# Moving the overflow-row weighting in the sparse hop loop from the vector engine to the scalar engine

A Trainium2 kernel in raw Bass, reviewed for correctness before it was run.

## The reference

~~~python
import numpy as np
import jax
import jax.numpy as jnp
def _softmax(x, axis=-1):
    return jax.nn.softmax(x, axis=axis)
def _gelu(x):
    return jax.nn.gelu(x, approximate=True)
def _silu(x):
    return jax.nn.silu(x)
def _sigmoid(x):
    return jax.nn.sigmoid(x)
def _layernorm(x, axis=-1, eps=1e-05):
    m = jnp.mean(x, axis=axis, keepdims=True)
    v = jnp.var(x, axis=axis, keepdims=True)
    return (x - m) / jnp.sqrt(v + eps)
def _scatter_add(tgt, idx, src, axis=0):
    return tgt.at[idx].add(src)
def _segment_sum(src, seg, n):
    return jax.ops.segment_sum(src, seg, n)
kernel_name = 'mk_gnn_resnorm_d4_gnn_r8_edce85'
def setup_inputs(seed: int=0):
    np.random.seed(seed)
    _w = jnp.asarray
    def _rec_inputs():
        import jax
        import jax.numpy as jnp
        _gk = jax.random.key(seed)
        x = -0.0001006 + 1 * jax.random.normal(jax.random.fold_in(_gk, 1), (12500, 48), jnp.float32)
        src = jax.random.randint(jax.random.fold_in(_gk, 2), (200000,), 0, 12500, jnp.int32)
        dst = jax.random.randint(jax.random.fold_in(_gk, 3), (200000,), 0, 12500, jnp.int32)
        _o = jnp.argsort(dst, stable=True)
        src = src[_o]
        dst = dst[_o]
        edge_attr_16 = 0.000196303 + 1.00016 * jax.random.normal(jax.random.fold_in(_gk, 12), (200000, 16), jnp.float32)
        edge_weight = jax.random.uniform(jax.random.fold_in(_gk, 14), (200000,), jnp.float32, 0.0, 1)
        return (x, src, dst, edge_attr_16, edge_weight)
    x, src, dst, edge_attr_16, edge_weight = _rec_inputs()
    def _L0_gnn_setup():
        import jax, jax.numpy as jnp
        import numpy as np
        K = 10
        ALPHA = 0.1
        N_NODES = 12500
        N_EDGES = 200000
        D_FEAT = 48
        key = jax.random.key(seed)
        k1, k2, k3, k4 = jax.random.split(key, 4)
        feat = jax.random.normal(k1, (N_NODES, D_FEAT), dtype=jnp.float32)
        edge_weight = jax.random.uniform(k2, (N_EDGES,), dtype=jnp.float32)
        src = jax.random.randint(k3, (N_EDGES,), 0, N_NODES, dtype=jnp.int32)
        dst = jax.random.randint(k4, (N_EDGES,), 0, N_NODES, dtype=jnp.int32)
        return {'feat': feat, 'edge_weight': edge_weight, 'src': src, 'dst': dst}
    _L0_gnn_all = _L0_gnn_setup()
    _L0_gnn_in = {k: v for k, v in _L0_gnn_all.items() if k in ()}
    del _L0_gnn_all
    def _L1_gnn_setup():
        import jax, jax.numpy as jnp
        import numpy as np
        N_NODES = 12500
        N_EDGES = 200000
        N_FEAT = 48
        N_EDGE_FEAT = 16
        HIDDEN = 128
        key = jax.random.key(seed)
        ks = jax.random.split(key, 8)
        tot = 2 * N_FEAT + N_EDGE_FEAT
        s1 = 1.0 / np.sqrt(tot)
        s2 = 1.0 / np.sqrt(HIDDEN)
        return {'x': jax.random.normal(ks[0], (N_NODES, N_FEAT), dtype=jnp.float32), 'edge_index': jax.random.randint(ks[1], (2, N_EDGES), 0, N_NODES, dtype=jnp.int64), 'edge_feat': jax.random.normal(ks[2], (N_EDGES, N_EDGE_FEAT), dtype=jnp.float32), 'W1': jax.random.normal(ks[3], (tot, HIDDEN), dtype=jnp.float32) * s1, 'b1': jnp.zeros((HIDDEN,), dtype=jnp.float32), 'W2': jax.random.normal(ks[4], (HIDDEN, HIDDEN), dtype=jnp.float32) * s2, 'b2': jnp.zeros((HIDDEN,), dtype=jnp.float32), 'W3': jax.random.normal(ks[5], (HIDDEN, N_FEAT), dtype=jnp.float32) * s2, 'b3': jnp.zeros((N_FEAT,), dtype=jnp.float32)}
    _L1_gnn_all = _L1_gnn_setup()
    _L1_gnn_in = {k: v for k, v in _L1_gnn_all.items() if k in ('W1', 'b1', 'W2', 'b2', 'W3', 'b3')}
    del _L1_gnn_all
    def _L2_gnn_setup():
        import jax, jax.numpy as jnp
        import numpy as np
        N_NODES = 6250
        N_EDGES = 200000
        D_IN = 48
        D_OUT = 48
        key = jax.random.key(seed)
        k1, k2, k3, k4 = jax.random.split(key, 4)
        features = jax.random.normal(k1, (N_NODES, D_IN), dtype=jnp.float32)
        src = jax.random.randint(k2, (N_EDGES,), 0, N_NODES, dtype=jnp.int64)
        dst = jax.random.randint(k3, (N_EDGES,), 0, N_NODES, dtype=jnp.int64)
        std = np.sqrt(2.0 / (D_IN + D_OUT))
        W = jax.random.normal(k4, (D_OUT, D_IN), dtype=jnp.float32) * std
        b = jnp.zeros((D_OUT,), dtype=jnp.float32)
        return {'features': features, 'src': src, 'dst': dst, 'W': W, 'b': b}
    _L2_gnn_all = _L2_gnn_setup()
    _L2_gnn_in = {k: v for k, v in _L2_gnn_all.items() if k in ('W', 'b')}
    del _L2_gnn_all
    def _L3_gnn_setup():
        import jax, jax.numpy as jnp
        import numpy as np
        N_NODES = 12500
        N_EDGES = 200000
        IN_CH = 48
        OUT_CH = 48
        BN_EPS = 1e-05
        key = jax.random.key(seed)
        k1, k2, k3, k4 = jax.random.split(key, 4)
        x = jax.random.normal(k1, (N_NODES, IN_CH), dtype=jnp.float32)
        edge_index = jax.random.randint(k2, (2, N_EDGES), 0, N_NODES, dtype=jnp.int32)
        W = jax.random.normal(k3, (IN_CH, OUT_CH), dtype=jnp.float32) * (1.0 / np.sqrt(IN_CH))
        b = jnp.zeros((OUT_CH,), dtype=jnp.float32)
        gamma = jnp.ones((OUT_CH,), dtype=jnp.float32)
        beta = jnp.zeros((OUT_CH,), dtype=jnp.float32)
        return {'x': x, 'edge_index': edge_index, 'W': W, 'b': b, 'gamma': gamma, 'beta': beta}
    _L3_gnn_all = _L3_gnn_setup()
    _L3_gnn_in = {k: v for k, v in _L3_gnn_all.items() if k in ('W', 'b', 'gamma', 'beta')}
    del _L3_gnn_all
    return {'x': x, 'src': src, 'dst': dst, 'edge_attr_16': edge_attr_16, 'edge_weight': edge_weight, 'L1_gnn_W1': _L1_gnn_in['W1'], 'L1_gnn_b1': _L1_gnn_in['b1'], 'L1_gnn_W2': _L1_gnn_in['W2'], 'L1_gnn_b2': _L1_gnn_in['b2'], 'L1_gnn_W3': _L1_gnn_in['W3'], 'L1_gnn_b3': _L1_gnn_in['b3'], 'L2_gnn_W': _L2_gnn_in['W'], 'L2_gnn_b': _L2_gnn_in['b'], 'L3_gnn_W': _L3_gnn_in['W'], 'L3_gnn_b': _L3_gnn_in['b'], 'L3_gnn_gamma': _L3_gnn_in['gamma'], 'L3_gnn_beta': _L3_gnn_in['beta']}
def reference(x, src, dst, edge_attr_16, edge_weight, L1_gnn_W1, L1_gnn_b1, L1_gnn_W2, L1_gnn_b2, L1_gnn_W3, L1_gnn_b3, L2_gnn_W, L2_gnn_b, L3_gnn_W, L3_gnn_b, L3_gnn_gamma, L3_gnn_beta):
    import jax
    import jax.numpy as jnp
    def _L0_gnn_ref(feat, edge_weight, src, dst):
        import jax, jax.numpy as jnp
        import numpy as np
        K = 10
        ALPHA = 0.1
        N_NODES = 12500
        N_EDGES = 200000
        D_FEAT = 48
        n = feat.shape[0]
        feat_0 = feat
        def step(f, _):
            msg = f[src] * edge_weight[:, None]
            agg = jax.ops.segment_sum(msg, dst, num_segments=n)
            f = (1.0 - ALPHA) * agg + ALPHA * feat_0
            return (f, None)
        out, _ = jax.lax.scan(step, feat, None, length=K)
        return out
    def _L1_gnn_ref(x, edge_index, edge_feat, W1, b1, W2, b2, W3, b3):
        import jax, jax.numpy as jnp
        import numpy as np
        N_NODES = 12500
        N_EDGES = 200000
        N_FEAT = 48
        N_EDGE_FEAT = 16
        HIDDEN = 128
        source = edge_index[0]
        target = edge_index[1]
        edge = jnp.concatenate([x[source], x[target], edge_feat], axis=-1)
        h = jax.nn.relu(edge @ W1 + b1)
        h = jax.nn.relu(h @ W2 + b2)
        message = h @ W3 + b3
        n = x.shape[0]
        msum = jax.ops.segment_sum(message, target, num_segments=n)
        cnt = jax.ops.segment_sum(jnp.ones((target.shape[0],), dtype=x.dtype), target, num_segments=n)
        update = msum / jnp.maximum(cnt, 1.0)[:, None]
        return x + update
    def _L2_gnn_ref(features, src, dst, W, b):
        import jax, jax.numpy as jnp
        import numpy as np
        N_NODES = 6250
        N_EDGES = 200000
        D_IN = 48
        D_OUT = 48
        n = features.shape[0]
        ones = jnp.ones(src.shape[0], dtype=features.dtype)
        out_deg = jax.ops.segment_sum(ones, src, num_segments=n)
        in_deg = jax.ops.segment_sum(ones, dst, num_segments=n)
        ci = jax.lax.rsqrt(jnp.maximum(out_deg, 1.0))
        cj = jax.lax.rsqrt(jnp.maximum(in_deg, 1.0))
        msg = features[src] * ci[src][:, None]
        agg = jax.ops.segment_sum(msg, dst, num_segments=n) * cj[:, None]
        h = jnp.where(in_deg[:, None] > 0, agg, features)
        out = jax.nn.relu(h @ W.T + b)
        return out
    def _L3_gnn_ref(x, edge_index, W, b, gamma, beta):
        import jax, jax.numpy as jnp
        import numpy as np
        N_NODES = 12500
        N_EDGES = 200000
        IN_CH = 48
        OUT_CH = 48
        BN_EPS = 1e-05
        N = x.shape[0]
        loops = jnp.arange(N, dtype=edge_index.dtype)
        src = jnp.concatenate([edge_index[0], loops])
        dst = jnp.concatenate([edge_index[1], loops])
        deg = jax.ops.segment_sum(jnp.ones_like(dst, dtype=x.dtype), dst, num_segments=N)
        dinv = jax.lax.rsqrt(deg)
        norm = dinv[src] * dinv[dst]
        h = x @ W
        msg = h[src] * norm[:, None]
        agg = jax.ops.segment_sum(msg, dst, num_segments=N) + b
        mean = jnp.mean(agg, axis=0)
        var = jnp.mean(jnp.square(agg - mean), axis=0)
        y = (agg - mean) * jax.lax.rsqrt(var + BN_EPS) * gamma + beta
        return jax.nn.relu(y)
    edge_index = jnp.stack([src, dst])
    x = _layernorm(x + _L0_gnn_ref(x, edge_weight, src, dst), axis=-1)
    x = _layernorm(x + _L1_gnn_ref(x, edge_index, edge_attr_16, L1_gnn_W1, L1_gnn_b1, L1_gnn_W2, L1_gnn_b2, L1_gnn_W3, L1_gnn_b3), axis=-1)
    x = _layernorm(x + _L2_gnn_ref(x, src, dst, L2_gnn_W, L2_gnn_b), axis=-1)
    x = _layernorm(x + _L3_gnn_ref(x, edge_index, L3_gnn_W, L3_gnn_b, L3_gnn_gamma, L3_gnn_beta), axis=-1)
    return x
_drawn_inputs = setup_inputs
def setup_inputs(seed=0):
    import zlib
    import numpy as np
    out = dict(_drawn_inputs(seed))
    spreads = {'L1_gnn_b1': (0.0, 0.1),
     'L1_gnn_b2': (0.0, 0.1),
     'L1_gnn_b3': (0.0, 0.1),
     'L2_gnn_b': (0.0, 0.1),
     'L3_gnn_b': (0.0, 0.1),
     'L3_gnn_gamma': (1.0, 0.2),
     'L3_gnn_beta': (0.0, 0.1)}
    factors = {}
    for name, (base, spread) in spreads.items():
        noise = np.random.default_rng([zlib.crc32(name.encode()), seed]).standard_normal(out[name].shape)
        drawn = base * np.exp(spread * noise) if base else spread * noise
        out[name] = jnp.asarray(drawn.astype(out[name].dtype))
    for name, factor in factors.items():
        out[name] = (out[name] * factor).astype(out[name].dtype)
    return out
~~~

## The kernel before

This version passed the check below.

Parts that the change does not touch are left out, as marked.

~~~python
from contextlib import ExitStack
import concourse.bass as bass
from concourse import mybir
P = 128
TILES = 8
SLOTS = 4
GROUP = P * TILES
WIN = 2 * P
F32 = mybir.dt.float32
BF16 = mybir.dt.bfloat16
FP8 = mybir.dt.float8e4
I32 = mybir.dt.int32
ALU = mybir.AluOpType
ACT = mybir.ActivationFunctionType
AX = mybir.AxisListType.X
HOPS = 10
START = 4
HC2 = 64
ALPHA = 0.1
EPS = 1e-5
CAP = 32
QB4 = P // CAP
NSRC = (18, 16, 16, 16, 16, 16)
NTILE = (18, 16, 16, 16, 16, 17)
OVR = 1
def build(nc, x, src, dst, edge_attr, edge_weight, W1, b1, W2, b2, W3, b3, L2_W, L2_b,
          L3_W, L3_b, gamma, beta, out):
    N, D = x.shape
    E = src.shape[0]
    DE = edge_attr.shape[1]
    H = W2.shape[0]
    KS = D + DE
    NB = -(-N // P)
    NFULL = N // P
    NREST = N - NFULL * P
    GFULL = E // GROUP
    EREST = E - GFULL * GROUP
    TP = EREST // TILES
    NG = -(-E // GROUP)
    NG += -NG % SLOTS
    WINDOWS = -(-NB // 2)
    HALF = TILES // 2
    HC = H + 1
    assert EREST % TILES == 0 and sum(NSRC) == NB and NB % 7 == 0
    NGRP = -(-NB // QB4)
    NSB = NB + 1
    SLOTW = NGRP * NSB
    NBATCH = len(NSRC)
    FIRST_TILE = [sum(NTILE[:b]) for b in range(NBATCH)]
    G_COLS = [n * P // 4 for n in NSRC]
    BATCH_COLS = [g + n * P // 2 for g, n in zip(G_COLS, NTILE)]
    BATCH_AT = [sum(BATCH_COLS[:b]) for b in range(NBATCH)]
    ROW_COLS = sum(BATCH_COLS)
    KEYS = 2 * NB
    ctx = ExitStack()
    with ctx:
        def sb(name, shape, dt=F32):
            return ctx.enter_context(nc.sbuf_tensor(name, shape, dt))
        def pb(name, shape, dt=F32):
            return ctx.enter_context(nc.psum_tensor(name, shape, dt))
        sems_by_name = {}
        def sem(name):
            if name not in sems_by_name:
                sems_by_name[name] = ctx.enter_context(nc.semaphore(name))
            return sems_by_name[name]
        def stage():
            held, names = ExitStack(), {}
            def local(name):
                if name not in names:
                    names[name] = held.enter_context(nc.semaphore(name))
# ... lines 71 to 73 left out
        dst_f = sb("dst_f", [P, NG + SLOTS, TILES])
        wslot = sb("wslot", [P, SLOTW])
        wgt = wslot[:, 0:(NG + 1) * TILES].rearrange("p (g k) -> p g k", k=TILES)
        base0 = sb("base0", [P, NG + 1])
        first0 = sb("first0", [P, NG + 1])
# ... lines 79 to 85 left out
        idx_ov = sb("idx_ov", [P, NGRP], I32)
        idx_now = sb("idx_now", [P, OVR], I32)
        ov_rows = sb("ov_rows", [P, OVR, D])
        xc_raw = sb("xc", [P, (NB + 1) * D])
        xc = xc_raw[:, 0:NB * D].rearrange("p (b f) -> p b f", f=D)
# ... lines 91 to 94 left out
        TMP_COLS = max(NB * D, 2 * 2 * HALF * P + 2 * HALF * P + HALF * (3 * H + 1) + 2 * P)
        A_TMP = (NB + 1) * HC
        A_HOT = A_TMP + TMP_COLS
        A_PARTS = A_HOT + SLOTS * TILES * WIN // 2
        A_MSG = A_PARTS + SLOTS * TILES * 3 * D // 2
        A_END = 30144
# ... lines 101 to 125 left out
        ones = sb("ones", [P, P])
        banks = pb("banks", [P, 8, 512])
        ps = [banks[:, 2 * i:2 * i + 2, :] for i in range(3)]
        psT, ps1, ps2 = ps[1][:, 0, :], ps[1][:, 1, :], ps[2][:, 0, :]
        degrees = banks[:, 6, 0:NB]
        table = nc.dram_tensor("node_table", (NB * P, D), F32).ap()
        table_v = table.rearrange("(p b) f -> p b f", p=P)
        in_order = nc.dram_tensor("node_rows", ((NB + 1) * P, D), F32).ap()
        gs = nc.dram_tensor("onehots", (NGRP * P, ROW_COLS), F32).ap()
# ... lines 135 to 159 left out
        with nc.Block() as block:
# ... lines 161 to 173 left out
            LOADS = 32 if TP else 16
            XLOADS = 32 if NREST else 16
# ... lines 176 to 185 left out
            def _(dve):
# ... lines 187 to 250 left out
                for g, p in ((slice(0, GFULL), P), (slice(GFULL, GFULL + 1), TP)):
                    if p and (g.stop > g.start):
                        link(nc.vector.tensor_tensor(src_hi[0:p, g, :], src_i[0:p, g, :], src_lo[0:p, g, :], ALU.subtract))
                        link(nc.vector.tensor_scalar(src_hi[0:p, g, :], src_hi[0:p, g, :], 1.0 / P, None, ALU.mult))
# ... lines 255 to 349 left out
        with nc.Block() as block:
            ranks = [banks[:, 2 * u:2 * u + 2, :] for u in range(2)]
            totals = [banks[:, 4 + u, 0:KEYS] for u in range(2)]
            @block.tensor
            def _(pe):
# ... lines 355 to 390 left out
            def _(dve):
# ... lines 392 to 399 left out
                def turn(t, last):
                    for j in range(4):
# ... lines 402 to 407 left out
                        for k in range(HALF):
                            m = nc.vector.tensor_tensor_reduce(out=picked_rank[:, k, :], in0=ranks[u][:, k // 2, k % 2 * KEYS:(k % 2 + 1) * KEYS],
                                                               in1=by_key[:, j, k, :], scale=1.0, scalar=0.0, op0=ALU.mult, op1=ALU.add,
                                                               accum_out=rank_now[:, h, u * HALF + k:u * HALF + k + 1])
                        m.then_inc(read_out, 1)
# ... lines 413 to 426 left out
        with nc.Block() as block:
            over, over_up, over_low, k_low, k_up = temp[0:5]
            per_group = banks[:, 0:4, 0:NG]
            def each_slot(v):
                return v.unsqueeze(2).broadcast_to(all_slots)
            @block.vector
            def _(dve):
# ... lines 434 to 483 left out
                dve.wait_ge(k_flag, 4)
                link(nc.vector.tensor_scalar(chk_rank[0:1, 0:1], banks[0:1, 4, 1:2], 0.5, None, ALU.is_lt))
                link(nc.vector.tensor_tensor(sweeps_i[:, 1:2], chk_rank[0:1, 0:1], sorted_ok[0:1, 0:1], ALU.mult))
            @block.tensor
            def _(pe):
# ... lines 489 to 493 left out
                pe.wait_ge(k_flag, 3)
                nc.tensor.matmul(banks[:, 4, 0:2], ones[:, :], chk_rank[:, 0:2], start=True, stop=True).then_inc(k_flag, 1)
        clear([k_step, k_flag])
        held.close()
# ... lines 498 to 501 left out
        def aggregate_block(weighted):
            TG = SLOTS
# ... lines 504 to 667 left out
        def place_slots():
            held, local = stage()
            slots = part(0, NGRP * QB4 * NSB)
            by_tile = [part(21660 + u * TILES * NSB, TILES * NSB).rearrange("p (k n) -> p k n", k=TILES) for u in range(2)]
            by_row = [part(at, TILES * CAP, BF16).rearrange("p (n k) -> p n k", k=TILES) for at in (23244, 25804)]
            rows_rep = part(26400, TILES * CAP, BF16).rearrange("p (n k) -> p n k", k=TILES)
# ... lines 674 to 678 left out
            with nc.Block() as block:
                @block.scalar
                def _(act):
                    with act.Fori(0, NG // 2) as t:
                        for u in range(2):
# ... lines 684 to 691 left out
                            for j in range(2 * HALF):
                                k, v = HALF + j // 2, j % 2
                                m = nc.scalar.activation(values[u][:, k, v, :], by_row[u][:, :, k], ACT.Copy, scale=value_now[:, u, j:j + 1])
                            m.then_inc(valued_a, 1)
                @block.vector
                def _(dve):
# ... lines 698 to 708 left out
                    def make_tiles(g, u):
                        shape = [P, TILES, NSB]
                        dve.wait_ge(summed, g + 1)
                        nc.vector.tensor_tensor(by_tile[u], iota[:, 0:NSB].unsqueeze(1).broadcast_to(shape),
                                                src_tile[:, bass.ds(g, 1), :].rearrange("p a k -> p (a k)").unsqueeze(2).broadcast_to(shape),
                                                ALU.is_equal).then_inc(tile_hot, 1)
                    def add_slots(g, u):
                        blk = dve.value_load(base_blk[0:1, bass.ds(g, 1)], min_val=0, max_val=NB - 1)
                        here = slots[:, bass.ds(blk * NSB, NSB)]
                        dve.wait_ge(summed, g + 3)
                        dve.wait_ge(placed, g + 3)
                        nc.vector.tensor_tensor(here, here, banks[:, u, 0:NSB], ALU.add).then_inc(placed, 1)
                    nc.vector.memset(slots, 0.0).then_inc(placed, 1)
                    dve.wait_ge(placed, 1)
# ... lines 723 to 745 left out
                def _(pe):
                    pe.sem_inc(summed, 2)
                    with pe.Fori(0, NG // 2) as t:
                        for u in range(2):
# ... lines 750 to 754 left out
                            for k in range(TILES):
                                m = nc.tensor.matmul(banks[:, u, 0:NSB], values[u][:, k, :, :].rearrange("p v n -> p (v n)"), by_tile[u][:, k, :],
                                                     start=k == 0, stop=k == TILES - 1)
                            m.then_inc(summed, 1)
            clear([prepared, valued_a, value_picked, free_seen, tile_hot, row_hot, valued, summed, placed])
            plane = [part(9900 + i * SLOTW, SLOTW) for i in range(4)]
            slots_v = slots.rearrange("p (d q s) -> p d q s", q=QB4, s=NSB)
            lo_key, dst_key = part(0, SLOTW), part(SLOTW, SLOTW)
            lo_b, dst_b = (part(at, SLOTW // 2 + 1, BF16)[:, 0:SLOTW] for at in (20000, 21300))
            count_rep = part(22600, P * max(NTILE) // 2, BF16).rearrange("p (e t) -> p e t", t=max(NTILE))
            moved, m_zero, d_step = local("slots_moved"), local("slots_zeroed"), local("decode_step")
            with nc.Block() as block:
                def move(eng, v):
                    n = 0
                    for q in range(QB4):
                        rows = slice(q * CAP, (q + 1) * CAP)
                        for h in range(2):
                            frm = slots_v[(v * 2 + h) * CAP:(v * 2 + h + 1) * CAP, :, :, :]
                            to = plane[v * 2 + h].rearrange("p (d s) -> p d s", s=NSB)[rows, :, :]
                            if h == 0:
                                eng.dma_start(to, frm[:, :, q, :]).then_inc(moved, 16)
# ... lines 776 to 788 left out
                def _(dve):
                    nc.vector.memset(plane[1][0:CAP, 0:NSB], 0.0).then_inc(m_zero, 1)
                    nc.vector.memset(plane[3][0:CAP, 0:NSB], 0.0).then_inc(m_zero, 1)
                    n = [0]
                    def link(ins):
# ... lines 794 to 798 left out
                    filled = plane[0]
                    link(nc.vector.tensor_tensor(wslot[:, :], plane[2], plane[3], ALU.add))
                    link(nc.vector.tensor_tensor(plane[0], plane[0], plane[1], ALU.add))
                    link(nc.vector.tensor_copy(a, plane[0]))
# ... lines 803 to 806 left out
                    link(nc.vector.tensor_scalar(filled, dst_key, 0.5, None, ALU.is_gt))
                    ov = [c.rearrange("p (d s) -> p d s", s=NSB)[:, :, NB] for c in (a, dst_n, lo_key)]
                    link(nc.vector.tensor_scalar(ov[1], ov[0], 16383, None, ALU.bitwise_and))
                    link(nc.vector.tensor_scalar(ov[1], ov[1], 7, None, ALU.arith_shift_right))
# ... lines 811 to 816 left out
                    link(nc.vector.tensor_copy(dst_b, dst_key))
                    link(nc.vector.tensor_copy(count_rep, iota_b[:, 0:P].unsqueeze(2).broadcast_to([P, P, max(NTILE)])))
            clear([moved, m_zero, d_step])
            packed = part(4950, ROW_COLS)
            hot_src = [part(25686 + u * 1152, 1152, BF16) for u in range(2)]
            turned = [banks[:, 3 * u:3 * u + 3, :].rearrange("p a n -> p (a n)").bitcast(BF16) for u in range(2)]
            src_hot, turned_done, g_kept, s_hot = (local(f"pack_{n}") for n in ("src_hot", "turned", "g_kept", "s_hot"))
            sent = [local(f"pack_sent{b}") for b in range(NBATCH)]
# ... lines 825 to 828 left out
            ACT_B = NBATCH - 1
            ACT_TILES = slice(FIRST_TILE[ACT_B], FIRST_TILE[ACT_B] + NTILE[ACT_B])
            neg_key = part(28700, NTILE[ACT_B])
            far = part(23800, NTILE[ACT_B] * P // 2, BF16)
            negated, s_far, s_hot_a = (local(f"pack_{n}") for n in ("negated", "s_far", "s_hot_a"))
            def src_tiles(b):
                return hot_src[b % 2][:, 0:NTILE[b] * P].rearrange("p (e t) -> p e t", t=NTILE[b])
            def by_tile_inner(to, keys):
                return nc.vector.tensor_tensor(to, count_rep[:, :, 0:to.shape[2]], keys.unsqueeze(1).broadcast_to(to.shape), ALU.is_equal)
# ... lines 838 to 843 left out
            with nc.Block() as block:
                @block.vector
                def _(dve):
                    nc.vector.memset(degrees, 0.0).then_inc(deg_zero, 1)
                    with dve.Fori(0, NGRP) as d:
                        for b in range(NBATCH):
                            at = bass.ds(d * NSB + FIRST_TILE[b], NTILE[b])
                            dve.wait_ge(turned_done, d * NBATCH + (b + 1))
                            if NTILE[b] > NSRC[b]:
                                nc.vector.tensor_scalar(hi_hot, iota[:, 0:NB], hi_key[:, bass.ds(d, 1)], None, ALU.is_equal)
                            by_tile_inner(src_tiles(b), lo_b[:, at]).then_inc(src_hot, 1)
# ... lines 855 to 860 left out
                def _(pe):
# ... lines 862 to 864 left out
                    with pe.Fori(0, NGRP) as d:
                        for b in range(NBATCH):
                            pe.wait_ge(src_hot, d * NBATCH + (b + 1))
                            pe.wait_ge(g_kept, d * NBATCH + (b + 1))
                            for i in range(NSRC[b]):
                                s = FIRST_TILE[b] + i
                                nc.tensor.matmul(degrees[:, s:s + 1], src_tiles(b)[:, :, i], ones_b[:, 0:1], start=False, stop=True,
                                                 skip_group_check=True)
                            if NTILE[b] > NSRC[b]:
                                nc.tensor.matmul(degrees, src_tiles(b)[:, :, NSRC[b]], hi_hot, start=False, stop=True, skip_group_check=True)
                            for i in range(NSRC[b]):
                                m = nc.tensor.transpose(turned[b % 2][:, i * P:(i + 1) * P], src_tiles(b)[:, :, i], ident_b[:, :])
                            m.then_inc(turned_done, 1)
                @block.scalar
                def _(act):
                    act.sem_inc(s_hot_a, 1)
                    with act.Fori(0, NGRP) as d:
                        act.wait_ge(s_hot_a, d + 1)
                        act.sem_inc(sent_seen, 1)
                        nc.scalar.activation(neg_key, dst_key[:, bass.ds(d * NSB + FIRST_TILE[ACT_B], NTILE[ACT_B])], ACT.Copy, scale=-1.0).then_inc(negated, 1)
                        act.wait_ge(negated, d + 1)
                        act.sem_inc(sent_seen, 1)
                        for b in range(NBATCH):
                            for i in range(b * 3, min(b * 3 + 3, NTILE[ACT_B])):
                                m = nc.scalar.activation(far[:, i * P:(i + 1) * P], iota_b[:, 0:P], ACT.Abs, bias=neg_key[:, i:i + 1])
                            m.then_inc(s_far, 1)
# ... lines 891 to 893 left out
                            g_part = packed[:, BATCH_AT[b]:BATCH_AT[b] + G_COLS[b]].bitcast(FP8)
                            for i in range(0, NSRC[b], 8):
                                n = min(8, NSRC[b] - i)
                                m = nc.scalar.copy(g_part[:, i * P:(i + n) * P], turned[b % 2][:, i * P:(i + n) * P], saturate=True)
                            m.then_inc(g_kept, 1)
                        act.wait_ge(s_far, d * NBATCH + NBATCH)
                        act.sem_inc(sent_seen, 1)
                        nc.scalar.activation(s_part(ACT_B), far, ACT.Relu, bias=1.0, scale=-1.0).then_inc(s_hot_a, 1)
                @block.sync
                def _(sp):
# ... lines 904 to 922 left out
        XCH = 7
        XBL = NB // XCH
        x_rest = part(4800, 4800)
        x_low = part(9600, 2400, BF16)
        RING_AT, MP_AT = 19776, 12000
        MT = max(NTILE)
        H_SPLIT = 2
        COPY_AFTER = 0
        mp = part(MP_AT, 3 * 3 * MT * D).rearrange("p (r c t f) -> p r c t f", r=3, c=3, t=MT)
        mp_b = part(MP_AT, 3 * 3 * MT * D, BF16).rearrange("p (r c t f two) -> p r c t f two", r=3, c=3, t=MT, two=2)
        ring = [part(RING_AT + b * max(BATCH_COLS), BATCH_COLS[b]) for b in range(NBATCH)]
        assert MP_AT + 3 * 3 * MT * D <= RING_AT and RING_AT + NBATCH * max(BATCH_COLS) <= A_END
        def spmm(x_raw, frm, again):
            held, local = stage()
            x_split = x_raw.bitcast(BF16).rearrange("p (n two) -> p n two", two=2)
            rest_split = x_rest.bitcast(BF16).rearrange("p (n two) -> p n two", two=2)
            x_taken, x_resting, x_ready, x_stored = (local(f"mul_{n}") for n in ("x_taken", "x_rest", "x_ready", "x_stored"))
            added_up, add_seen, top_seen, top_done, slot_seen, ov_seen, g_seen, ov_picked, g_done, s_done, m_done, r_done, lo_done, evac, ov_done = (
                local(f"mul_{n}") for n in ("added_up", "add_seen", "top_seen", "top_done", "slot_seen", "overflow_seen", "gather_seen", "overflow_picked", "gathered", "scattered", "weighted", "rest", "low", "evacuated", "overflow"))
            ring_in = [local(f"mul_ring_in{b}") for b in range(NBATCH)]
            ov_in = [local(f"mul_ov_in{u}") for u in range(OVR)]
            def chunk(c, n=D):
                return slice(c * XBL * D, (c + 1) * XBL * D)
            with nc.Block() as block:
                @block.sync
                def _(sp):
                    def fetch(d, b):
                        sp.dma_start(ring[b], gs[bass.ds(d * P, P), BATCH_AT[b]:BATCH_AT[b] + BATCH_COLS[b]]).then_inc(ring_in[b], 16)
                    for b in range(NBATCH):
                        fetch(0, b)
                    if again:
                        sp.wait_ge(x_taken, XCH)
                        sp.dma_start(table_v, xc_raw[:, 0:NB * D].rearrange("p (b f) -> p b f", f=D)).then_inc(x_stored, 16)
                    with sp.Fori(1, NGRP) as d:
                        for b in range(NBATCH):
                            sp.wait_ge(s_done, d * NBATCH + (b - NBATCH + 1 + 3))
                            sp.sem_inc(slot_seen, 1)
                            fetch(d, b)
                def bank_tiles(b, h):
                    n = NTILE[b] - NSRC[b] if h == H_SPLIT - 1 else 0
                    per = NSRC[b] // 2
                    if H_SPLIT == 2:
                        return slice(h * per, h * per + per + n), banks[:, 2 * (b % 2) + h, 0:(per + n) * D].rearrange("p (t f) -> p t f", f=D)
                    return slice(0, NSRC[b]), banks[:, 2 * (b % 2):2 * (b % 2) + 2, 0:per * D].rearrange("p h (t f) -> p h t f", f=D)
                def as_bank(v):
                    return v if H_SPLIT == 2 else v.rearrange("p (h t) f -> p h t f", h=2)
                @block.scalar
                def _(act):
                    if again:
                        for c in range(XCH):
                            nc.scalar.copy(x_raw[:, chunk(c)], accD_raw[:, chunk(c)]).then_inc(x_taken, 1)
                    def copy_sums(d):
                        act.wait_ge(s_done, d * NBATCH + 3)
                        act.wait_ge(added_up, d * 3)
                        act.sem_inc(top_seen, 1)
                        nc.scalar.copy(group_sums[:, :].rearrange("p (q f) -> p q f", q=QB4), banks[:, 4:8, 0:3 * D]).then_inc(evac, 1)
                    def turn(d, first):
                        for b in range(NBATCH):
                            n = d * NBATCH + b
                            act.wait_ge(s_done, n + 1)
                            act.sem_inc(top_seen, 1)
                            for h in range(H_SPLIT):
                                tiles, bank = bank_tiles(b, h)
                                if NTILE[b] > NSRC[b] and h == H_SPLIT - 1:
                                    act.wait_ge(ov_done, d + (1 + OVR))
                                    act.sem_inc(top_seen, 1)
                                act.wait_ge(m_done, n * H_SPLIT + (h + 1))
                                m = nc.scalar.copy(as_bank(mp_b[:, b % 3, 0, tiles, :, 1]), bank)
                                if H_SPLIT == 1 and NTILE[b] > NSRC[b]:
                                    m = nc.scalar.copy(mp_b[:, b % 3, 0, NSRC[b], :, 1], banks[:, 2 * (b % 2) + 1, NSRC[b] // 2 * D:(NSRC[b] // 2 + 1) * D])
                                m.then_inc(top_done, 1)
                                if b == 1 and h == COPY_AFTER and not first:
                                    copy_sums(d)
                    act.sem_inc(evac, 1)
                    turn(0, True)
                    with act.Fori(1, NGRP) as d:
                        turn(d, False)
                    copy_sums(NGRP)
                @block.gpsimd
                def _(pool):
                    for c in range(XCH):
                        pool.wait_ge(x_resting, c + 1)
                        nc.gpsimd.tensor_tensor(x_low[:, chunk(c)], x_rest[:, chunk(c)], rest_split[:, chunk(c), 1], ALU.subtract).then_inc(x_ready, 1)
                    def add_up(d, c):
                        here = accD_raw[:, bass.ds((d - 1) * (QB4 * D), QB4 * D)].rearrange("p (q f) -> p q f", q=QB4)
                        start = frm[:, bass.ds((d - 1) * (QB4 * D), QB4 * D)].rearrange("p (q f) -> p q f", q=QB4)
                        if c == 0:
                            pool.wait_ge(evac, d + 1)
                        pool.wait_ge(added_up, d * 3 + c)
                        pool.sem_inc(add_seen, 1)
                        nc.gpsimd.tensor_tensor(here, here if c else start, sums[:, :, c, :], ALU.add).then_inc(added_up, 1)
                    pool.sem_inc(added_up, 3)
                    pool.sem_inc(ov_done, OVR)
                    def turn(t, first):
                        for i in range(OVR):
                            for b in range(NBATCH):
                                n = t * (OVR * NBATCH) + (i * NBATCH + b)
                                pool.wait_ge(r_done, n * H_SPLIT + 3 * H_SPLIT)
                                nc.gpsimd.tensor_tensor(mp[:, b % 3, 2, 0:NTILE[b], :], mp[:, b % 3, 1, 0:NTILE[b], :],
                                                        mp_b[:, b % 3, 1, 0:NTILE[b], :, 1], ALU.subtract).then_inc(lo_done, 1)
                                if b == (2 if first else 0):
                                    if again and first:
                                        pool.wait_ge(x_stored, 16)
                                    pool.wait_ge(ov_done, t * OVR + (i + 1))
                                    nc.gpsimd.tensor_copy(idx_now[:, i:i + 1], idx_ov[:, bass.ds(t * OVR + i, 1)]).then_inc(ov_picked, 1)
                                    pool.wait_ge(ov_picked, t * OVR + (i + 1))
                                    pool.sem_inc(ov_seen, 1)
                                    pool.indirect_dma_start(
                                        out=ov_rows[:, i, :], out_offset=None, in_=table,
                                        in_offset=bass.IndirectOffsetOnAxis(ap=idx_now[:, i:i + 1], axis=0),
                                    ).then_inc(ov_in[i], 16)
                                if b >= 3 and not first:
                                    add_up(t * OVR + i, b - 3)
                    turn(0, True)
                    with pool.Fori(1, NGRP // OVR) as t:
                        turn(t, False)
                    for c in range(3):
                        add_up(NGRP, c)
                @block.vector
                def _(dve):
                    for c in range(XCH):
                        if again:
                            dve.wait_ge(x_taken, c + 1)
                        nc.vector.tensor_tensor(x_rest[:, chunk(c)], x_raw[:, chunk(c)], x_split[:, chunk(c), 1], ALU.subtract).then_inc(x_resting, 1)
                    dve.sem_inc(r_done, 2 * H_SPLIT)
                    def turn(t):
                        for i in range(OVR):
                            d = t * OVR + i
                            for b in range(NBATCH):
                                n = d * NBATCH + b
                                r, g, e = b % 3, NSRC[b], NTILE[b]
                                half = g // 2
                                at = d * NSB + FIRST_TILE[b]
                                dve.wait_ge(g_done, n + 1)
                                if e > g:
                                    dve.wait_ge(ov_in[i], t * 16 + 16)
                                    nc.vector.tensor_scalar(banks[:, 2 * (b % 2) + 1, half * D:(half + 1) * D], ov_rows[:, i, :], wslot[:, bass.ds(at + g, 1)], None,
                                                            ALU.mult).then_inc(ov_done, 1)
                                for h in range(H_SPLIT):
                                    if H_SPLIT == 2:
                                        bank = banks[:, 2 * (b % 2) + h, 0:half * D].rearrange("p (t f) -> p t f", f=D)
                                        w = wslot[:, bass.ds(at + h * half, half)].unsqueeze(2).broadcast_to([P, half, D])
                                    else:
                                        bank = banks[:, 2 * (b % 2):2 * (b % 2) + 2, 0:half * D].rearrange("p h (t f) -> p h t f", f=D)
                                        w = wslot[:, bass.ds(at, g)].rearrange("p (h t) -> p h t", h=2).unsqueeze(3).broadcast_to([P, 2, half, D])
                                    nc.vector.tensor_tensor(bank, bank, w, ALU.mult).then_inc(m_done, 1)
                                for h in range(H_SPLIT):
                                    tiles, bank = bank_tiles(b, h)
                                    dve.wait_ge(top_done, n * H_SPLIT + (h + 1))
                                    m = nc.vector.tensor_tensor(as_bank(mp[:, r, 1, tiles, :]), bank, as_bank(mp_b[:, r, 0, tiles, :, 1]), ALU.subtract)
                                    if H_SPLIT == 1 and e > g:
                                        m = nc.vector.tensor_tensor(mp[:, r, 1, g, :], banks[:, 2 * (b % 2) + 1, half * D:(half + 1) * D], mp_b[:, r, 0, g, :, 1], ALU.subtract)
                                    m.then_inc(r_done, 1)
                    with dve.Fori(0, NGRP // OVR) as t:
                        turn(t)
                @block.tensor
                def _(pe):
                    def gather(d, b):
                        pe.wait_ge(ring_in[b], d * 16 + 16)
                        pe.wait_ge(r_done, (d * NBATCH + (b + 1)) * H_SPLIT)
                        pe.sem_inc(g_seen, 1)
                        hot = ring[b][:, 0:G_COLS[b]].bitcast(FP8)
                        half = NSRC[b] // 2
                        for i in range(NSRC[b]):
                            s = FIRST_TILE[b] + i
                            if i == 0 or s % XBL == 0:
                                pe.wait_ge(x_ready, s // XBL + 1)
                            cols = slice(s * D, (s + 1) * D)
                            to = banks[:, 2 * (b % 2) + i // half, i % half * D:(i % half + 1) * D]
                            for c, x_part in enumerate((x_split[:, cols, 1], rest_split[:, cols, 1], x_low[:, cols])):
                                m = nc.tensor.matmul(to, hot[:, i * P:(i + 1) * P], x_part, start=c == 0, stop=c == 2)
                        m.then_inc(g_done, 1)
                    def scatter(d, b):
                        n = d * NBATCH + b
                        pe.wait_ge(lo_done, n + 1)
                        if b == 0:
                            pe.wait_ge(evac, d + 1)
                        hot = ring[b][:, G_COLS[b]:BATCH_COLS[b]].bitcast(BF16)
                        for i in range(NTILE[b]):
                            for q in range(QB4):
                                rows = slice(q * CAP, (q + 1) * CAP)
                                m = nc.tensor.matmul(banks[:, 4 + q, 0:3 * D], hot[rows, i * P:(i + 1) * P], mp_b[rows, b % 3, :, i, :, 1],
                                                     start=b == 0 and i == 0, stop=b == NBATCH - 1 and i == NTILE[b] - 1)
                        m.then_inc(s_done, 1)
                    pe.sem_inc(s_done, 3)
                    gather(0, 0)
                    gather(0, 1)
                    with pe.Fori(0, NGRP - 1) as d:
                        for b in range(NBATCH):
                            gather(d + (b + 2) // NBATCH, (b + 2) % NBATCH)
                            scatter(d, b)
                    for b in range(NBATCH):
                        if b + 2 < NBATCH:
                            gather(NGRP - 1, b + 2)
                        scatter(NGRP - 1, b)
            clear([x_taken, x_resting, x_ready, x_stored, added_up, add_seen, top_seen, top_done, slot_seen, ov_seen, g_seen, ov_picked, g_done, s_done, m_done, r_done, lo_done, evac, ov_done, *ring_in], ov_in)
            held.close()
        def aggregate_counted(x_raw):
# ... lines 1121 to 1144 left out
        with nc.Block() as block:
            @block.vector
            def _(dve):
                nc.vector.memset(f01[:, NB - 1, :], 0.0).then_inc(x_again, 1)
                nc.vector.memset(acc[:, 0:(NB + 1) * (D + 1)], 0.0)
                nc.vector.memset(xc_raw[:, NB * D:(NB + 1) * D], 0.0)
                nc.vector.memset(wslot[:, :], 1.0)
            @block.sync
            def _(sp):
# ... lines 1154 to 1208 left out
        HQ = HALF * P
        HD = D + 1
        P3 = 3 * HD
        assert KS == HC2
        AT = SLOTS * TILES * KS
        HT = AT + SLOTS * TILES * DE
# ... lines 1215 to 1236 left out
        first_at = l1_part(NG + 1).bitcast(I32)
        psM = banks[:, 5, 0:HALF * D].rearrange("p (k f) -> p k f", k=HALF)
        totals = [banks[:, 0:2, 0:P3], banks[:, 6:8, 0:P3]]
        gathered, attr_in, dst_in, xwin_in, idx_ready = (slot_sems(f"l1_{n}") for n in ("gathered", "attr", "dst", "xwin", "idx"))
        (window, taken, dloc_ready, attr_placed, hotT_ready, hot_ready, transposed, rowsT_ready, lin1, h1T_ready, lin2, h2T_ready,
# ... lines 1242 to 1244 left out
        NT = NG // SLOTS
        QT = 2 * SLOTS
        FREE = 2 * SLOTS
# ... lines 1248 to 1269 left out
        with nc.Fori(0, sweeps1):
            with nc.Block() as block:
                @block.sync
                def _(sp):
# ... lines 1274 to 1296 left out
                    for u in range(SLOTS):
                        g = (NT - 1) * SLOTS + u
                        at, p = (g, P) if g < GFULL else (g, TP) if g == GFULL and TP else (0, P if GFULL else TP)
                        load_dst(at, u, p, 2 * g - 6)
                        load_xwin(g, u, 2 * g - 6 + FREE)
# ... lines 1302 to 1346 left out
                def _(dve):
# ... lines 1348 to 1383 left out
                    def step(i, at):
# ... lines 1385 to 1390 left out
                        if live(next_half[0]):
                            turn_dst(*next_half, (i + 1) // 2 % SLOTS, other)
                        if live(next_group[0]) and not now:
                            make_onehots(*next_group, (i // 2 + 1) % SLOTS)
                        if live(q3):
                            when(dve, mid_ready, q3 + 1)
                            nc.vector.tensor_tensor(parts[:, other, :, 2 * HD:2 * HD + D], rest[:, other, :, :], parts[:, other, :, HD:HD + D],
                                                    ALU.subtract).then_inc(lo_ready, 1)
                        if live(done[0]) and now:
                            q, g, t = done
                            when(dve, summed_q, q + 2)
# ... lines 1402 to 1456 left out
        CH = 7
        TURNS = NB // CH
        assert NB % CH == 0 and TURNS % 2 == 0
        def node_linear(width, frm, weight, to):
            stage = work[:, 0:CH * width].rearrange("p (c f) -> p c f", c=CH)
# ... lines 1462 to 1464 left out
            F = min(CH, 4)
# ... lines 1466 to 1633 left out
_INS = ["x", "src", "dst", "edge_attr_16", "edge_weight", "L1_gnn_W1", "L1_gnn_b1", "L1_gnn_W2", "L1_gnn_b2",
        "L1_gnn_W3", "L1_gnn_b3", "L2_gnn_W", "L2_gnn_b", "L3_gnn_W", "L3_gnn_b", "L3_gnn_gamma", "L3_gnn_beta"]
def kernel(**inputs):
# ... lines 1637 to 1642 left out
    for name in _INS:
        a = np.ascontiguousarray(inputs[name])
        arrays[f"in_{name}"] = a
        args.append(nc.dram_tensor(f"in_{name}", a.shape, mb.dt.from_np(a.dtype), kind="ExternalInput").ap())
    out = nc.dram_tensor("out", inputs["x"].shape, mb.dt.float32, kind="ExternalOutput").ap()
# ... lines 1648 to 1650 left out
~~~

## The change

In `spmm`, each slot group has one overflow row per partition, which is fetched by indirect DMA, scaled by its weight and placed as a seventeenth tile beside the gathered tiles of the last batch. The change moves that scaling from the vector engine, which carries most of the elementwise work, to the scalar engine as a `Copy` activation with a per-partition scale. The scalar engine waits for the row and the gather, writes the tile, signals `ov_done`, and then continues with its usual high-part copies.

~~~diff
--- before.py
+++ after.py
@@ -980,13 +980,18 @@
                         for b in range(NBATCH):
                             n = d * NBATCH + b
                             act.wait_ge(s_done, n + 1)
                             act.sem_inc(top_seen, 1)
+                            if NTILE[b] > NSRC[b]:
+                                act.wait_ge(ov_in[0], d * 16 + 16)
+                                act.wait_ge(g_done, n + 1)
+                                act.sem_inc(top_seen, 1)
+                                nc.scalar.activation(banks[:, 2 * (b % 2) + 1, NSRC[b] // 2 * D:(NSRC[b] // 2 + 1) * D], ov_rows[:, 0, :], ACT.Copy,
+                                                     scale=wslot[:, bass.ds(d * NSB + FIRST_TILE[b] + NSRC[b], 1)]).then_inc(ov_done, 1)
+                                act.wait_ge(ov_done, d + (1 + OVR))
+                                act.sem_inc(top_seen, 1)
                             for h in range(H_SPLIT):
                                 tiles, bank = bank_tiles(b, h)
-                                if NTILE[b] > NSRC[b] and h == H_SPLIT - 1:
-                                    act.wait_ge(ov_done, d + (1 + OVR))
-                                    act.sem_inc(top_seen, 1)
                                 act.wait_ge(m_done, n * H_SPLIT + (h + 1))
                                 m = nc.scalar.copy(as_bank(mp_b[:, b % 3, 0, tiles, :, 1]), bank)
                                 if H_SPLIT == 1 and NTILE[b] > NSRC[b]:
                                     m = nc.scalar.copy(mp_b[:, b % 3, 0, NSRC[b], :, 1], banks[:, 2 * (b % 2) + 1, NSRC[b] // 2 * D:(NSRC[b] // 2 + 1) * D])
@@ -1053,12 +1058,8 @@
                                 r, g, e = b % 3, NSRC[b], NTILE[b]
                                 half = g // 2
                                 at = d * NSB + FIRST_TILE[b]
                                 dve.wait_ge(g_done, n + 1)
-                                if e > g:
-                                    dve.wait_ge(ov_in[i], t * 16 + 16)
-                                    nc.vector.tensor_scalar(banks[:, 2 * (b % 2) + 1, half * D:(half + 1) * D], ov_rows[:, i, :], wslot[:, bass.ds(at + g, 1)], None,
-                                                            ALU.mult).then_inc(ov_done, 1)
                                 for h in range(H_SPLIT):
                                     if H_SPLIT == 2:
                                         bank = banks[:, 2 * (b % 2) + h, 0:half * D].rearrange("p (t f) -> p t f", f=D)
                                         w = wslot[:, bass.ds(at + h * half, half)].unsqueeze(2).broadcast_to([P, half, D])
~~~

## The check

The check is the build for the chip, then a run in the instruction-level simulator with its race detector on. The run must end, and the outputs must be finite and agree with the reference within bounds. The ways it can end:

A. it passes
B. a data race: two accesses to the same memory (SBUF, PSUM or DRAM) that nothing orders, a PSUM bank conflict among them
C. a semaphore race: a wait that different increments can meet, or an increment or clear that is not ordered with a wait and can change what the wait sees
D. deadlock or hang: instructions wait on each other for ever, whether the build finds the cycle, the simulator stops, or the run times out
E. NaN or inf turns up in an output or on the way
F. wrong values: finite, but they differ from the reference by more than the check allows
G. a read of memory that was never written or still holds another tile's data, or an access out of bounds
H. the build refuses the kernel: no space, an operand or instruction that the hardware rules do not allow, or a check of the builder such as low-precision accumulation
I. the chip stops the program with an error

## The review, before the run

**Where it runs.** `NTILE[b] > NSRC[b]` holds only for b = 5 (17 against 16; batch 0 is 18 against 18). There `2 * (b % 2) + 1` is 3 and `NSRC[b] // 2 * D` is 384. The new activation therefore writes bank 3, columns 384:432, on all 128 partitions, once in each of the NGRP = 25 groups.

**Bank 3, ACT against DVE (least trusted).**
- With n = 6d + 5, ACT starts the write after `act.wait_ge(ov_in[0], d * 16 + 16)` and `act.wait_ge(g_done, n + 1)`.
- DVE starts its weighting after the same `dve.wait_ge(g_done, n + 1)`. It multiplies bank 2 (h = 0), then bank 3 columns 0:384 in place (h = 1).
- Before the change DVE did the overflow write itself, so program order kept it apart from the bank-3 multiply. DVE now waits on neither `ov_in` nor `ov_done`.
- ACT waits on `m_done` only after its write, for the copies. So no edge runs from the ACT write to the DVE h = 1 multiply, nor the other way.
- The columns are disjoint, but the bank and all four quadrants are shared. The Trainium skill's PSUM page says two engines on the same bank and quadrant collide even at disjoint columns, and asks for guarding by bank.
- The rest of `spmm` keeps that rule: ACT copies bank 2 while DVE multiplies bank 3, and DVE subtracts bank 2 while ACT copies bank 3.

**Does timing hide it?** Often the 48-column write would finish during DVE's 384-column bank-2 multiply. Nothing guarantees this.
- In the first group the indirect DMA is issued only at b = 2, after Pool's subtraction and, when `again`, after `x_stored`.
- DVE needs only batches 3 and 4 before it reaches batch 5, so `ov_in` can arrive while DVE is already in bank 3.
- A detector that looks for ordering finds none in any trip.

**Other orderings, checked.**
- Earlier use of bank 3: gather n waits `r_done >= (n + 1) * 2`. With 4 pre-counted, batch n−2 is fully subtracted, so `g_done` covers the ACT write.
- Later reads of columns 384:432: the ACT copy follows `ov_done >= d + 2` and `m_done`. The DVE subtract follows `top_done`. Both are ordered.
- Next gather into bank 3: it waits on `r_done`, which follows `top_done`. Safe.
- `ov_rows` reuse: Pool waits `ov_done >= t + 1` before the next fetch, so the ACT read of group t−1 has completed. Safe.
- `mp_b` ring of three: the `s_done` wait is unchanged.
- `wslot` is only read inside this block.

**Semaphores.**
- `ov_done` gets 1 from Pool and one per group from ACT. ACT needs d + 2, which requires both. Pool's first wait is met by its own earlier increment, and ACT's first increment needs Pool's DMA.
- `ov_in[0]` cannot receive group d + 1's 16 before ACT has passed group d's wait.
- `top_seen` is only a local carrier and is still cleared.

**Deadlock.** The overflow fetch depends on batch 0 (batch 2 in the first group) and on the previous group's `ov_done`. It never depends on batch 5 of the same group. PE issues gather n after scatter n−3, so the added `g_done` wait closes no cycle.

**Build.** The output is fp32 into PSUM. `ACT.Copy` with a `[P, 1]` scale is used elsewhere. A register-offset scale on ACT is less proven here: `place_slots` uses a fixed `value_now`, while the old DVE scalar was already register-offset. This is a small residual risk.

**Numerics and bounds.** It is the same fp32 product. The index `d * 99 + 82 + 16` is at most 2474, inside 25 × 99 = 2475. The tile is written before any read.

Chances: A 15%, B 73%, C 3%, D 2%, E 1%, F 1%, G 1%, H 4%, I 0%.

Forecast: B

## The result

The version failed with a data race.

~~~text
PsumBankConflict: PSUM bank conflict (core 0): Activation WRITE(banks) and the earlier DVE WRITE(banks) both use PSUM bank 3, partitions 0-31, and nothing orders them: the earlier instruction is DVE instruction #6365 and engine Activation is only synchronized with DVE instructions through #6361. Two engines may not access one 2048-byte PSUM bank within the same 32-partition quadrant at the same time, reads included and whether or not their bytes overlap (here partitions 0-127 on DVE and 0-127 on Activation): the bank is one single-ported RAM per partition and the hardware does not arbitrate. On trn2 the NEFF runs to completion and NRT reports TRAINIUM_NC_ERROR_TYPE_PSUM_COLLISION (NRT_EXEC_COMPLETED_WITH_ERR, code 1004), a colliding read can return corrupted data and a colliding Activation or DVE write is mostly dropped; measured for every pairing of a PE write, an Activation read or write and a DVE read or write in one block, clean across quadrants and across banks. Order the two with a semaphore wait, or put them on different banks. (neuron-cc's scheduler fences such pairs, in a pass concourse does not run; Tile serializes the accesses to each PSUM bank.)
Prior Instruction I-2562 : DVE TensorTensor out=[dt.float32@banks_set+1536:[[4096, 128], [1, 384]]] in=[dt.float32@banks_set+1536:[[4096, 128], [1, 384]], dt.float32@wslot_set:R[DVE_tmp_2567][[2475, 128], [1, 8], [0, 48]]] op=AluOpType.mult  update:S[mul_weighted]++1
Current Instruction I-2121 : ACT Activation out=[dt.float32@banks_set+1920:[[4096, 128], [1, 48]]] in=[dt.float32@ov_rows_set:[[48, 128], [1, 48]], 0, dt.float32@wslot_set+98:[[2475, 128], [1, 1]], 0] func=ActivationFunctionType.Copy  update:S[mul_overflow]++1
~~~

## The repair

A later version passed the same check. Against the failing version:

~~~diff
--- before.py
+++ after.py
@@ -975,29 +975,29 @@
                         act.wait_ge(s_done, d * NBATCH + 3)
                         act.wait_ge(added_up, d * 3)
                         act.sem_inc(top_seen, 1)
                         nc.scalar.copy(group_sums[:, :].rearrange("p (q f) -> p q f", q=QB4), banks[:, 4:8, 0:3 * D]).then_inc(evac, 1)
                     def turn(d, first):
                         for b in range(NBATCH):
                             n = d * NBATCH + b
                             act.wait_ge(s_done, n + 1)
                             act.sem_inc(top_seen, 1)
-                            if NTILE[b] > NSRC[b]:
-                                act.wait_ge(ov_in[0], d * 16 + 16)
-                                act.wait_ge(g_done, n + 1)
-                                act.sem_inc(top_seen, 1)
-                                nc.scalar.activation(banks[:, 2 * (b % 2) + 1, NSRC[b] // 2 * D:(NSRC[b] // 2 + 1) * D], ov_rows[:, 0, :], ACT.Copy,
-                                                     scale=wslot[:, bass.ds(d * NSB + FIRST_TILE[b] + NSRC[b], 1)]).then_inc(ov_done, 1)
-                                act.wait_ge(ov_done, d + (1 + OVR))
-                                act.sem_inc(top_seen, 1)
                             for h in range(H_SPLIT):
                                 tiles, bank = bank_tiles(b, h)
                                 act.wait_ge(m_done, n * H_SPLIT + (h + 1))
+                                if NTILE[b] > NSRC[b] and h == H_SPLIT - 1:
+                                    act.sem_inc(top_seen, 1)
+                                    act.wait_ge(ov_in[0], d * 16 + 16)
+                                    act.sem_inc(top_seen, 1)
+                                    nc.scalar.activation(banks[:, 2 * (b % 2) + 1, NSRC[b] // 2 * D:(NSRC[b] // 2 + 1) * D], ov_rows[:, 0, :], ACT.Copy,
+                                                         scale=wslot[:, bass.ds(d * NSB + FIRST_TILE[b] + NSRC[b], 1)]).then_inc(ov_done, 1)
+                                    act.wait_ge(ov_done, d + (1 + OVR))
+                                    act.sem_inc(top_seen, 1)
                                 m = nc.scalar.copy(as_bank(mp_b[:, b % 3, 0, tiles, :, 1]), bank)
                                 if H_SPLIT == 1 and NTILE[b] > NSRC[b]:
                                     m = nc.scalar.copy(mp_b[:, b % 3, 0, NSRC[b], :, 1], banks[:, 2 * (b % 2) + 1, NSRC[b] // 2 * D:(NSRC[b] // 2 + 1) * D])
                                 m.then_inc(top_done, 1)
                                 if b == 1 and h == COPY_AFTER and not first:
                                     copy_sums(d)
                     act.sem_inc(evac, 1)
                     turn(0, True)
                     with act.Fori(1, NGRP) as d:
~~~

## Which parts matter

Each of these was run through the same check:

- only the part of the repair at lines 984 to 991 (from `if NTILE[b] > NSRC[b]:`) of the failing version: deadlocked ("DeadlockException: Deadlock detected! / simulate(): machine quiescent with 40 timeline(s) still parked — deadlock: /   core 0 I-14080: parked on SemWait { wait: SyncWait { sync_type: semaphore, id: 172, ant_name: Some("mul_overflow"), wait_mode: sem_ge_reg, wait_value: None, wait_reg: Some("Pool_tmp_2276") }, receive_overhead_ns: 8 }")
- only the part of the repair at lines 995 to 995 (from `m = nc.scalar.copy(as_bank(mp_b[:, b % 3, 0, tiles, :, 1]), bank)`) of the failing version: failed with a data race, as before

## Why

**The two accesses.** `NTILE[b] > NSRC[b]` holds only for b = 5, where NTILE is 17 and NSRC is 16. There `2 * (b % 2) + 1` is bank 3 and `NSRC[b] // 2 * D` is column 384. The new `nc.scalar.activation` therefore writes element 3·512 + 384 = 1920 onward, 48 wide. That is `banks_set+1920` in the message. Its scale is at `wslot_set+98` with no register: d·99 + 82 + 16 = 98 at d = 0. So it is the activation of `turn(0, True)`, batch 5.

The other party is DVE's `nc.vector.tensor_tensor(bank, bank, w, ALU.mult)` with h = 1, at `banks_set+1536`, 384 columns. The columns are disjoint, but the bank and all partitions are shared.

**Why nothing orders them.** Before its write, ACT waits for `ov_in[0]` and for `g_done` of n + 1. DVE begins the same batch after the same `g_done`. Once past that point, the two engines are independent until `m_done`, which ACT waits for only after its write. DVE, for its part, waits on nothing that follows the ACT write until `top_done`, which comes after its multiplies.

The old DVE `tensor_scalar` needed no such edge. It stood on the same engine as the multiply, and ACT touched bank 3 only after `m_done`.

**The numbers.** ACT's latest knowledge of DVE comes from batch 4, whose last `m_done` wait covers the h = 1 multiply. After that, DVE runs two subtracts of batch 4, then the h = 0 and h = 1 multiplies of batch 5. The last of these is four tensor instructions on. This matches "synchronized with DVE instructions through #6361" against #6365, if the numbering counts only tensor instructions.

**The repair.** The activation moves inside the `h` loop, under `h == H_SPLIT - 1`, after `act.wait_ge(m_done, n * H_SPLIT + (h + 1))`. With h = 1 that wait is n·2 + 2, so DVE's bank-3 multiply has finished. DVE's next access to bank 3 is the h = 1 subtract. It waits for `top_done`, which ACT increments after the write, the `ov_done` wait and the copy. Both sides are now ordered, so this is a cure rather than a silencing of the check.

Dropping `act.wait_ge(g_done, n + 1)` is safe, since DVE's multiply already waited for it.

**The runs of parts.** Both halves of the move are needed.
- Adding the late block (line 995) while keeping the early one still races, because the early write remains.
- Deleting the early block alone deadlocks. `ov_done` then receives only Pool's own `pool.sem_inc(ov_done, OVR)`, which comes before Pool's first turn. At t = 0 Pool's wait asks for 1 and passes. At t = 1 `pool.wait_ge(ov_done, t * OVR + (i + 1))` asks for 2, and the group-0 increment that should come earlier from ACT no longer exists. That is a missing increment rather than a cycle, and it matches the parked `mul_overflow` wait with a Pool register.

The removal of the DVE `tensor_scalar` is not at fault, for the repair keeps it removed. The `H_SPLIT == 1` lines play no part, since H_SPLIT is 2.

**Not settled.** The evidence does not show whether the two accesses overlapped in time. The message reports only a missing order. Nor does any run test whether the two new `top_seen` increments and the renewed `ov_done` wait are each required.

## On a chip

It can do harm on a chip. The Trainium skill's PSUM page says two engines on one bank and quadrant at once raise a collision even at disjoint columns, with status 1004 and a colliding ACT or DVE write mostly dropped. The code leaves the pair unordered in every group, but no run shows whether the two accesses would actually coincide on hardware.

## The review in hindsight

The review named both the letter and the cause. The deciding step was "So no edge runs from the ACT write to the DVE h = 1 multiply, nor the other way." It reached this by listing what each engine waits for before touching bank 3, and by refusing to let disjoint columns excuse a shared bank.

It also gave a sound reason why the first group is exposed: the indirect DMA is issued only at b = 2. The reported activation is indeed the d = 0 one, and the DVE write is the earlier of the pair.

One remark had no support: "Often the 48-column write would finish during DVE's 384-column bank-2 multiply." No timing was worked out for it, and in the reported trip DVE's bank-3 multiply came first. The forecast did not lean on it. The small doubt about a register-offset scale on ACT did not materialise, since the repaired version keeps that operand and passes.

## What to carry to other kernels

When an instruction moves from one engine to another, list every neighbour on the old engine that program order kept apart from it, and find a semaphore edge for each. For PSUM, do this by bank and quadrant rather than by column. Two engines released by the same semaphore are not ordered with each other by that semaphore. A moved instruction also takes its increments with it, so removing one place without adding the other can leave a waiter with nothing to meet.
